# A change to a kernel

A Trainium2 kernel in raw Bass. Each change is traced through the code before it is run; then its result is given, and at the end why.

## The inputs

From the reference program:

~~~python
kernel_name = 'mk_metaformer_d1_conv_nchw256_r4_e2d788'
_drawn_inputs = setup_inputs
def setup_inputs(seed: int=0):
    np.random.seed(seed)
    _w = jnp.asarray
    def _rec_inputs():
        import jax
        import jax.numpy as jnp
        _gk = jax.random.key(seed)
        x = -0.000125 + 0.9999 * jax.random.normal(jax.random.fold_in(_gk, 1), (32, 64, 16, 16), jnp.float32)
        return x
    x = _rec_inputs()
    def _L0_conv_setup():
        import jax, jax.numpy as jnp
        import numpy as np
        _E2M1_GRID = np.array([0.0, 0.5, 1.0, 1.5, 2.0, 3.0, 4.0, 6.0], dtype=np.float32)
        _E2M1_MIDS = np.array([0.25, 0.75, 1.25, 1.75, 2.5, 3.5, 5.0], dtype=np.float32)
        _BLOCK = 16
        def fake_quant_nvfp4(t):
            shape = t.shape
            v = t.reshape(-1, _BLOCK)
            amax = jnp.max(jnp.abs(v), axis=-1, keepdims=True)
            exp = jnp.ceil(jnp.log2(jnp.maximum(amax, jnp.float32(1e-30)) / 6.0))
            scale = jnp.where(amax > 0, jnp.exp2(exp), jnp.float32(1.0))
            u = v / scale
            a = jnp.abs(u)
            grid = jnp.asarray(_E2M1_GRID, dtype=t.dtype)
            mids = jnp.asarray(_E2M1_MIDS, dtype=t.dtype)
            idx = jnp.digitize(a, mids)
            q = jnp.sign(u) * grid[idx]
            return (q * scale).reshape(shape)
        key = jax.random.key(seed)
        kx, kw = jax.random.split(key)
        x = jax.random.normal(kx, (32, 64, 16, 16), dtype=jnp.float32)
        w = jax.random.normal(kw, (64, 64, 3, 3), dtype=jnp.float32) * 0.05
        return {'x': x, 'w': w}
    _L0_conv_all = _L0_conv_setup()
    _L0_conv_in = {k: v for k, v in _L0_conv_all.items() if k in ('w',)}
    del _L0_conv_all
    def _L0_ffn_setup():
        import jax, jax.numpy as jnp
        import numpy as np
        B, T, D, H, E = (16, 1024, 64, 128, 8)
        key = jax.random.key(seed)
        ks = jax.random.split(key, 5)
        x = jax.random.normal(ks[0], (B, T, D), dtype=jnp.float32)
        gate_w = jax.random.normal(ks[1], (D, E), dtype=jnp.float32) * 0.02
        gate_b = jnp.zeros((E,), dtype=jnp.float32)
        W1 = jax.random.normal(ks[2], (E, D, H), dtype=jnp.float32) * 0.02
        b1 = jnp.zeros((E, H), dtype=jnp.float32)
        W2 = jax.random.normal(ks[3], (E, H, D), dtype=jnp.float32) * 0.02
        b2 = jnp.zeros((E, D), dtype=jnp.float32)
        return {'x': x, 'gate_w': gate_w, 'gate_b': gate_b, 'W1': W1, 'b1': b1, 'W2': W2, 'b2': b2}
    _L0_ffn_all = _L0_ffn_setup()
    _L0_ffn_in = {k: v for k, v in _L0_ffn_all.items() if k in ('gate_w', 'gate_b', 'W1', 'b1', 'W2', 'b2')}
    del _L0_ffn_all
    return {'x': x, 'L0_conv_w': _L0_conv_in['w'], 'L0_ffn_gate_w': _L0_ffn_in['gate_w'], 'L0_ffn_gate_b': _L0_ffn_in['gate_b'], 'L0_ffn_W1': _L0_ffn_in['W1'], 'L0_ffn_b1': _L0_ffn_in['b1'], 'L0_ffn_W2': _L0_ffn_in['W2'], 'L0_ffn_b2': _L0_ffn_in['b2']}
def setup_inputs(seed=0):
    import zlib
    import numpy as np
    out = dict(_drawn_inputs(seed))
    spreads = {'L0_ffn_gate_b': (0.0, 0.666), 'L0_ffn_b1': (0.0, 0.8), 'L0_ffn_b2': (0.0, 0.592)}
    factors = {'L0_ffn_gate_w': 5.115, 'L0_ffn_W1': 8.0, 'L0_ffn_W2': 8.0}
    for name, (base, spread) in spreads.items():
        noise = np.random.default_rng([zlib.crc32(name.encode()), seed]).standard_normal(out[name].shape)
        drawn = base * np.exp(spread * noise) if base else spread * noise
        out[name] = jnp.asarray(drawn.astype(out[name].dtype))
    for name, factor in factors.items():
        out[name] = (out[name] * factor).astype(out[name].dtype)
    return out
~~~

## The kernel

This version passes the check below. Parts that the changes do not touch are left out, as marked.

~~~python
import concourse.bass as bass
from concourse import mybir
from contextlib import ExitStack
IMAGES, CH, SIDE = 32, 64, 16
PIX = SIDE * SIDE
EXPERTS, HIDDEN = 8, 128
TAPS = 9
PAIRS = IMAGES // 2
NCH = 8
COLS = PAIRS * PIX
W = COLS // NCH
TILES = W // 128
GROUPS = 2 * TILES
CTOK = GROUPS * 128
BLK = 16
PAD = SIDE + 2
HALF_IN = CH // 2
WBLK = HALF_IN * TAPS // BLK
# ... lines 19 to 21 left out
H_PAIR = [0, 1, 2, 0, 1, 2, 0, 1]
G2_LAG = 2
EXP_MASK = 0x7F800000
MANT_TOP = 0x00400000
SIGN_BIT = -0x80000000
ABS_MASK = 0x7FFFFFFF
MAGIC = 1.5 * 2.0 ** 22
ONE_BITS_2 = 0x7F000000
BELOW_4_3 = 1.33333325386047363281
AMAX_FLOOR = 1e-30
WSCALE = 2.0 ** 13
E2M1_MIDS = (5.0, 3.5, 2.5, 1.75, 1.25, 0.75, 0.25)
def program(nc, x, conv_w, gate_w, gate_b, W1, b1, W2, b2, out):
    fp32, fp16, bf16 = mybir.dt.float32, mybir.dt.float16, mybir.dt.bfloat16
    i32, u32 = mybir.dt.int32, mybir.dt.uint32
    ALU, ACT, AX = mybir.AluOpType, mybir.ActivationFunctionType, mybir.AxisListType
    ds = bass.ds
# ... lines 39 to 42 left out
    W2_d = W2.rearrange("e h d -> h e d")
    row_of = lambda v: v.rearrange("(a n) -> a n", a=1)
    ctx = ExitStack()
    with ctx:
        def sb(name, shape, dt=fp32):
            return ctx.enter_context(nc.sbuf_tensor(name, shape, dt))
        def sem(name):
            return ctx.enter_context(nc.semaphore(name))
        x_sb = sb("x_sb", [128, COLS])
        x2 = sb("x2", [128, COLS])
        work = sb("work", [128, COLS])
        p_sb = work[:, :].rearrange("p (k n) -> p k n", k=P_RING)
        xn = sb("xn", [128, COLS])
        qpad = sb("qpad", [128, PAIRS, PAD, PAD], bf16)
        hl = sb("hl", [128, NCH, GROUPS, 2, CH], fp16)
        xT = sb("xT", [128, NCH * CTOK], fp16)
        ssum = sb("ssum", [128, NCH, GROUPS])
        std = sb("std", [128, NCH, GROUPS])
        rstd = sb("rstd", [128, NCH, GROUPS])
        amax = sb("amax", [128, W // BLK])
        bscale = sb("bscale", [128, W // BLK])
        logit = sb("logit", [128, NCH, GROUPS, EXPERTS])
        lmax = sb("lmax", [128, NCH, GROUPS])
        ex = sb("ex", [128, NCH, GROUPS, EXPERTS])
        lcur = sb("lcur", [128, GROUPS, EXPERTS])
        top = sb("top", [128, GROUPS, 8])
        topi = sb("topi", [128, GROUPS, 8], u32)
        esum = sb("esum", [128, GROUPS])
        rsum = sb("rsum", [128, GROUPS])
        sel1 = sb("sel1", [128, GROUPS, EXPERTS])
        sel2 = sb("sel2", [128, GROUPS, EXPERTS])
        sel = sb("sel", [128, GROUPS, EXPERTS])
        picked = sb("picked", [128, GROUPS, EXPERTS])
        gate = sb("gate", [128, EXPERTS, GROUPS])
        gateT = sb("gateT", [EXPERTS * GROUPS, 128])
        gate8 = sb("gate8", [128, CTOK])
        grow = sb("grow", [1, EXPERTS * CTOK])
        gbc = sb("gbc", [128, EXPERTS, CTOK])
        o_sb = sb("o_sb", [128, 2, W])
# ... lines 82 to 84 left out
        stack_id = sb("stack_id", [128, CH], bf16)
        iota_i = sb("iota_i", [128, GROUPS, EXPERTS], i32)
        iota_e = sb("iota_e", [128, GROUPS, EXPERTS])
        eps1 = sb("eps1", [128, 1])
        eps2 = sb("eps2", [128, 1])
        NW = EXPERTS * HIDDEN
        w_raw = sb("w_raw", [128, NW + EXPERTS])
        scratch = gbc[:, :, :].rearrange("p e n -> p (e n)")
        w_sc = scratch[:, 0:NW + EXPERTS]
        w_hi = sb("w_hi", [128, NW + EXPERTS], fp16)
        w_lo = sb("w_lo", [128, NW + EXPERTS], fp16)
# ... lines 96 to 100 left out
        w2_sb = sb("w2_sb", [128, EXPERTS, CH])
        b1_raw = sb("b1_raw", [EXPERTS, HIDDEN])
        b1_sb = sb("b1_sb", [128, EXPERTS])
        b2_sb = sb("b2_sb", [128, CH])
        gb_row = sb("gb_row", [1, EXPERTS])
        gb_sb = sb("gb_sb", [128, EXPERTS])
        cw = sb("cw", [128, HALF_IN * TAPS])
        CWN = HALF_IN * TAPS
        cw_u, cw_a, cw_n, cw_m = (scratch[:, 2 * NW + k * CWN:2 * NW + (k + 1) * CWN] for k in range(4))
        cw_max = sb("cw_max", [128, WBLK])
        cw_pow = sb("cw_pow", [128, WBLK])
        cw_inv = sb("cw_inv", [128, WBLK])
        cw_scale = sb("cw_scale", [128, WBLK])
        cw_x = sb("cw_x", [128, TAPS, 2, 2, HALF_IN], bf16)
        cw_bd = sb("cw_bd", [128, TAPS, 2, CH], bf16)
        ps = ctx.enter_context(nc.psum_tensor("ps", [128, 8 * W], fp32))
        ACC, SPARE = 6, 7
        CWT = (NCH - 2) * W
        B1T = NCH * W - 128
        x_in = [sem(f"x_in{c}") for c in range(NCH)]
        w_in = sem("w_in")
        cw_in = sem("cw_in")
        w2_in = sem("w2_in")
        b_in = sem("b_in")
# ... lines 125 to 131 stand in the diff
        w_hi_ready = sem("w_hi_ready")
# ... lines 133 to 138 stand in the diff
        b1T_ready = sem("b1T_ready")
        b1_ready = sem("b1_ready")
        dve_link = sem("dve_link")
        cent1 = sem("cent1")
# ... lines 143 to 151 stand in the diff
        cent2 = sem("cent2")
# ... lines 153 to 158 stand in the diff
        hlT_ready = sem("hlT_ready")
        xT_ready = sem("xT_ready")
        logits_done = sem("logits_done")
        z_ready = sem("z_ready")
        exp_ready = sem("exp_ready")
        gate_ready = sem("gate_ready")
        gateT_done = sem("gateT_done")
        gateT_ready = sem("gateT_ready")
        gate8_zero = sem("gate8_zero")
# ... lines 168 to 178 left out
        def wait_alone(eng, *waits):
            held = []
            for k, (_, v) in enumerate(waits):
                if not isinstance(v, int):
# ... lines 183 to 188 left out
            for (s, _), v in zip(waits, held):
                eng.wait_ge(s, v)
        def bank(b, n=W):
            return ps[:, ds(b * W, n)]
        def by_group(ap):
            return ap.rearrange("p (g c) -> p g c", c=CH)
        @block.sync
        def _(sp):
            for c in range(NCH):
                sp.dma_start(x_sb[:, c * W:(c + 1) * W].rearrange("p (q n) -> p q n", n=PIX),
                             x_d[:, 2 * c:2 * c + 2, :]).then_inc(x_in[c], 16)
            def gate_rows(c):
                wait_alone(sp, (gateT_ready, c + 1))
                if not (isinstance(c, int) and c == 0):
                    wait_alone(sp, (gbc_ready, UNITS * c))
                sp.dma_start(grow[0:1, :], gateT[:, :]).then_inc(grow_in, 16)
                if not (isinstance(c, int) and c == 0):
                    wait_alone(sp, (g2_done, UNITS * (c - 1) + 1))
                sp.dma_start(gate8[0:EXPERTS, :], gateT[:, :]).then_inc(gate8_in, 16)
            def store(c, slot):
# ... lines 209 to 215 stand in the diff
                for s in range(2):
                    store(2 * i + s, s)
                    gate_rows(2 * i + s + 2)
            store(NCH - 2, 0)
            store(NCH - 1, 1)
            for s in range(2):
                sp.wait_ge(o_stored[s], 16 * (NCH // 2))
        @block.gpsimd
        def _(pool):
            count = [0]
            def link(ins):
                count[0] += 1
                ins.then_inc(pool_link, 1)
                pool.wait_ge(pool_link, count[0])
            pool.memset(center[:, :], 0.0)
            pool.memset(identf[:, :], 0.0)
            link(pool.memset(identh[:, :], 0.0))
            pool.memset(center[0:CH, 0:CH], -1.0 / CH)
            link(pool.memset(center[CH:128, CH:128], -1.0 / CH))
            diag = dict(compare_op=ALU.not_equal, base=0, pattern=[[-1, 128]], channel_multiplier=1)
            pool.affine_select(out=center[:, :], in_=center[:, :], fill=1.0 - 1.0 / CH, **diag).then_inc(const_ready, 1)
            pool.affine_select(out=identf[:, :], in_=identf[:, :], fill=1.0, **diag).then_inc(const_ready, 1)
            pool.affine_select(out=identh[:, :], in_=identh[:, :], fill=1.0, **diag).then_inc(const_ready, 1)
            link(pool.memset(stack_id[:, :], 0.0))
            link(pool.affine_select(out=stack_id[:, :], in_=stack_id[:, :], fill=1.0, compare_op=ALU.not_equal,
                                    base=0, pattern=[[-1, CH]], channel_multiplier=1))
            pool.affine_select(out=stack_id[:, :], in_=stack_id[:, :], fill=1.0, compare_op=ALU.not_equal,
                               base=-CH, pattern=[[-1, CH]], channel_multiplier=1).then_inc(const_ready, 1)
            pool.memset(eps1[:, :], LN1_EPS)
# ... lines 245 to 252 stand in the diff
                               w_raw[:, 0:NW].rearrange("p (e h) -> p e h", e=EXPERTS),
                               w_inv[:, 0:EXPERTS].unsqueeze(2).to_broadcast([128, EXPERTS, HIDDEN]), ALU.mult)
            pool.tensor_tensor(w_sc[:, NW:NW + EXPERTS], w_raw[:, NW:NW + EXPERTS],
                               w_inv[:, EXPERTS:EXPERTS + 1].to_broadcast([128, EXPERTS]), ALU.mult).then_inc(w_sc_ready, 1)
            pool.wait_ge(w_hi_ready, 1)
            pool.tensor_tensor(w_lo[:, :], w_sc[:, :], w_hi[:, :], ALU.subtract).then_inc(w_lo_ready, 1)
            pool.wait_ge(b_in, 64)
# ... lines 260 to 266 stand in the diff
                                   ALU.subtract).then_inc(q_ready, 1)
            with pool.Fori(0, NCH) as c:
                pool.wait_ge(xh_ready, c + 1)
                pool.tensor_tensor(hl[:, ds(c, 1), :, 1, :].rearrange("p z (r t) c -> p (z t) r c", r=2),
                                   xn[:, ds(c * W, W)].rearrange("p (t r c) -> p t r c", r=2, c=CH),
                                   hl[:, ds(c, 1), :, 0, :].rearrange("p z (r t) c -> p (z t) r c", r=2),
                                   ALU.subtract).then_inc(xl_ready, 1)
            def broadcast_gates(c):
                pool.wait_ge(grow_in, 16 * (c + 1))
                for e in range(EXPERTS):
                    if not (isinstance(c, int) and c == 0):
# ... lines 278 to 280 left out
            with pool.Fori(1, NCH) as c:
                broadcast_gates(c)
        @block.scalar
        def _(act):
            for half in range(2):
                act.dma_start(cw[half * CH:(half + 1) * CH, :], cw_d[half, :, :]).then_inc(cw_in, 16)
# ... lines 287 to 298 stand in the diff
            def deviation(c, summed, eps, ready):
                act.wait_ge(summed, c + 1)
# ... lines 301 to 306 stand in the diff
                deviation(c - 1, ss1, eps1, std1)
            deviation(NCH - 1, ss1, eps1, std1)
            act.wait_ge(w_sc_ready, 1)
            act.activation(w_hi[:, :], w_sc[:, :], ACT.Copy).then_inc(w_hi_ready, 1)
            act.wait_ge(b1T_ready, 1)
            act.activation(b1_sb[:, :], ps[:, B1T:B1T + EXPERTS], ACT.Copy).then_inc(b1_ready, 1)
            act.wait_ge(cwT_ready, 1)
            act.wait_ge(cwx_zero, 1)
            for r in range(2):
                lanes = slice(r * CH, (r + 1) * CH)
# ... lines 317 to 327 stand in the diff
                               xn[:, ds(c * W, W)].rearrange("p (t r c) -> p t r c", r=2, c=CH), ACT.Copy).then_inc(xh_ready, 1)
            def take_xT(c):
                act.wait_ge(hlT_ready, c + 1)
                act.activation(xT[:, ds(c * CTOK, CTOK)], ps[:, :].bitcast(fp16)[:, ds(c * CTOK, CTOK)], ACT.Copy).then_inc(xT_ready, 1)
# ... lines 332 to 346 stand in the diff
                if not (isinstance(c, int) and c == 0):
                    act.wait_ge(grow_in, 16 * c)
                    act.wait_ge(gate8_in, 16 * c)
                act.activation(gateT[:, :], ps[0:EXPERTS * GROUPS, SPARE * W:SPARE * W + 128], ACT.Copy).then_inc(gateT_ready, 1)
            def gelus(c, last=False):
                for u in range(UNITS):
# ... lines 353 to 361 stand in the diff
        @block.vector
        def _(dve):
            count = [0]
            base = [0]
            def link(ins, stand=False):
                count[0] += 1
                ins.then_inc(dve_link, 1)
                if stand:
                    wait_alone(dve, (dve_link, base[0] + count[0]))
                else:
                    dve.wait_ge(dve_link, base[0] + count[0])
            def loop(first, last, per, body):
                start = count[0]
                with dve.Fori(first, last) as c:
                    base[0], count[0] = (c - first) * per + start, 0
# ... lines 377 to 386 stand in the diff
            link(dve.tensor_reduce(cw_max[:, :], blocks(cw), AX.X, ALU.max, apply_absolute_value=True))
            link(dve.tensor_scalar(cw_max[:, :], cw_max[:, :], AMAX_FLOOR, BELOW_4_3, ALU.max, ALU.mult))
            link(dve.tensor_scalar(cw_pow[:, :].bitcast(i32), cw_max[:, :].bitcast(i32), EXP_MASK, None, ALU.bitwise_and))
            link(dve.tensor_scalar(cw_inv[:, :].bitcast(i32), cw_pow[:, :].bitcast(i32), -1.0, float(ONE_BITS_2), ALU.mult, ALU.add))
# ... lines 391 to 432 stand in the diff
            link(dve.tensor_scalar(w_inv[:, :].bitcast(i32), w_pow[:, :].bitcast(i32), -1.0, float(ONE_BITS_2), ALU.mult, ALU.add))
# ... lines 434 to 460 stand in the diff
                l = logit[:, ds(c, 1), :, :].rearrange("p z g e -> p (z g) e")
                link(dve.scalar_tensor_tensor(l, ps[:, ds(c * W, GROUPS * EXPERTS)].rearrange("p (g e) -> p g e", e=EXPERTS),
                                              w_back[:, EXPERTS:EXPERTS + 1],
                                              gb_sb[:, :].unsqueeze(1).to_broadcast([128, GROUPS, EXPERTS]), ALU.mult, ALU.add))
                m = lmax[:, ds(c, 1), :].rearrange("p z g -> p (z g)")
# ... lines 466 to 472 stand in the diff
                for g in groups:
                    last = dve.max(top[:, g, :], lcur[:, g, :])
                link(last, stand=True)
            def route_index(groups):
# ... lines 477 to 492 stand in the diff
                                  wide_e(rsum[:, :].unsqueeze(2)), ALU.mult).then_inc(gate_ready, 1)
            def weigh(c, u):
                n = UNITS * c + u
                dve.wait_ge(gelu_done, n + 1)
                dve.wait_ge(gbc_ready, n + 1)
                if not (isinstance(n, int) and n < P_RING):
                    dve.wait_ge(g2_done, n - P_RING + 1)
                dve.tensor_tensor(p_sb[:, u % P_RING, :], bank(2 * H_PAIR[u], 2 * W), gbc[:, u, :],
                                  ALU.mult).then_inc(p_ready, 1)
            def finish(c, slot, stored):
                dve.wait_ge(g2_done, UNITS * (c + 1))
                if stored is not None:
                    dve.wait_ge(o_stored[slot], stored)
                dve.tensor_tensor(o_sb[:, slot, :], bank(ACC), x2[:, ds(c * W, W)], ALU.add).then_inc(o_ready, 1)
            def ffn(c, slot_before, stored, route=True, first=False):
                for u in range(UNITS):
# ... lines 509 to 527 stand in the diff
            start = count[0]
            with dve.Fori(1, (NCH - 2) // 2) as i:
                base[0], count[0] = (i - 1) * (2 * PER) + start, 0
                for s in range(2):
                    ffn(2 * i + 1 + s, s, 16 * i)
                assert count[0] == 2 * PER, count[0]
            base[0], count[0] = 0, start + 2 * PER * ((NCH - 2) // 2 - 1)
            ffn(NCH - 1, 0, 16 * (NCH // 2 - 1), route=False)
            finish(NCH - 1, 1, 16 * (NCH // 2 - 1))
        @block.tensor
        def _(pe):
            pe.wait_ge(const_ready, 5)
            def center_chunk(c, src, done):
                for t in range(TILES):
                    col = c * W + t * 128
                    last = pe.matmul(ps[:, col:col + 128], src[:, col:col + 128], center[:, :], start=True, stop=True)
                last.then_inc(done, 1)
# ... lines 545 to 547 left out
            for c in range(NCH):
                if c == NCH - 2:
                    pe.wait_ge(xn1_ready, NCH)
                    pe.wait_ge(cwx_ready, 1)
                    for k in range(TAPS):
                        last = pe.matmul(ps[:, CWT + k * CH:CWT + (k + 1) * CH],
                                         cw_x[:, k, :, :, :].rearrange("p a b c -> p (a b c)"), stack_id[:, :],
                                         start=True, stop=True)
                    last.then_inc(cwT_ready, 1)
                    pe.wait_ge(b_in, 64)
                    pe.transpose(ps[:, B1T:B1T + EXPERTS], b1_raw[:, :], identf[0:EXPERTS, 0:EXPERTS]).then_inc(b1T_ready, 1)
                    pe.wait_ge(cwbd_ready, 2)
                    pe.wait_ge(b1_ready, 1)
                pe.wait_ge(xn1_ready, c + 1)
                for t in range(TILES):
                    col = c * W + t * 128
                    last = pe.transpose(ps[:, col:col + 128], xn[:, col:col + 128], identf[:, :])
                last.then_inc(xnT_ready, 1)
            with pe.Fori(0, NCH) as c:
                pe.wait_ge(q_ready, c + 1)
                for k in range(TAPS):
                    last = pe.matmul(bank(c), cw_bd[:, k, :, :].rearrange("p r o -> p (r o)"),
                                     qpad[:, ds(2 * c, 2), k // 3:k // 3 + SIDE, k % 3:k % 3 + SIDE],
                                     start=(k == 0), stop=(k == TAPS - 1))
                last.then_inc(conv_done, 1)
            for c in range(NCH):
                pe.wait_ge(x2_ready, c + 1)
                center_chunk(c, x2, cent2)
            def transpose_halves(c):
                pe.wait_ge(xl_ready, c + 1)
                for g in range(GROUPS):
                    col = c * CTOK + g * 128
                    last = pe.transpose(ps[:, :].bitcast(fp16)[:, col:col + 128],
                                        hl[:, c, g, :, :].rearrange("p z c -> p (z c)"), identh[:, :])
                last.then_inc(hlT_ready, 1)
            def logits(c):
                pe.wait_ge(xT_ready, c + 1)
                for g in range(GROUPS):
                    for wgt in (w_hi, w_lo):
                        last = pe.matmul(ps[:, c * W + g * EXPERTS:c * W + (g + 1) * EXPERTS],
                                         xT[:, c * CTOK + g * 128:c * CTOK + (g + 1) * 128], wgt[:, NW:NW + EXPERTS],
                                         start=(wgt is w_hi), stop=(wgt is w_lo))
                last.then_inc(logits_done, 1)
            pe.wait_ge(w_lo_ready, 1)
            for c in range(NCH):
                transpose_halves(c)
                if c >= 2:
                    logits(c - 2)
            logits(NCH - 2)
            logits(NCH - 1)
# ... lines 598 to 603 stand in the diff
                             gate[:, :, :].rearrange("p e g -> p (e g)"), identf[:, :]).then_inc(gateT_done, 1)
            def first_product(c, u):
                if isinstance(c, int) and c == 0:
                    if u < 3:
                        pe.wait_ge(z_ready, 2 * (u + 1))
                    else:
# ... lines 610 to 614 left out
                for w_half in (w_hi, w_lo):
                    for r in range(2):
                        last = pe.matmul(bank(2 * H_PAIR[u] + r), w_half[:, u * HIDDEN:(u + 1) * HIDDEN],
                                         xT[:, ds(c * CTOK + r * W, W)], start=(w_half is w_hi), stop=(w_half is w_lo))
                last.then_inc(g1_done, 1)
            def second_product(c, u):
                if u == 0:
# ... lines 622 to 627 stand in the diff
                pe.wait_ge(p_ready, UNITS * c + u + 1)
                for r in range(2):
                    last = pe.matmul(ps[r * CH:(r + 1) * CH, ACC * W:(ACC + 1) * W], w2_sb[:, u, :],
                                     p_sb[:, u % P_RING, r * W:(r + 1) * W], start=False, stop=(u == UNITS - 1))
                last.then_inc(g2_done, 1)
# ... lines 633 to 646 stand in the diff
            ffn(NCH - 1, route=False)
            for u in range(UNITS - G2_LAG, UNITS):
                second_product(NCH - 1, u)
def kernel(x, L0_conv_w, L0_ffn_gate_w, L0_ffn_gate_b, L0_ffn_W1, L0_ffn_b1, L0_ffn_W2, L0_ffn_b2):
    import numpy as np
    import concourse.bacc as bacc
# ... lines 653 to 655 left out
    given = dict(x=x, conv_w=L0_conv_w, gate_w=L0_ffn_gate_w, gate_b=L0_ffn_gate_b,
                 W1=L0_ffn_W1, b1=L0_ffn_b1, W2=L0_ffn_W2, b2=L0_ffn_b2)
# ... lines 658 to 661 left out
    program(nc, out=out, **aps)
    result = run_bass_kernel_spmd(nc, [arrays], core_ids=[0])
    return result.results[0]["out"]
~~~

## The check

Each version is built for the chip and then run in the instruction-level simulator with its race detector on. The run must end, and the outputs must be finite and agree with the reference within bounds. A version can fail by a data race, a semaphore race, a deadlock, NaN or inf, wrong values, a read of memory that it has not written, or a refusal by the build. The simulator fills memory that was never written with NaN and refuses most reads of bytes that still belong to an earlier tile. The race detector takes semaphore waits and drains, with what follows from them, as order. Queue order serves between TensorE's matmuls and transposes, except in the row-tile case below; on another engine it does not order a compute instruction's write after an earlier compute instruction's read, whatever the distance. It also counts as data races, when nothing orders them, two engines on one PSUM bank and 32-partition quadrant, reads included; two matmuls from different row tiles of one tiling mode into one bank and quadrant; and two Pool instructions in which different Q7 cores both read or both write the same 16 partitions, the cores being counted from each operand's start partition. A wait on an engine's compute instruction covers its earlier compute instructions. Most reads of SBUF or PSUM bytes last written under another tensor's name are refused, padding included.

## Change 1, to the kernel above

~~~diff
--- before.py
+++ after.py
@@ -125,7 +125,7 @@
         const_ready = sem("const_ready")
         pool_link = sem("pool_link")
         border_zero = sem("border_zero")
-        waits_amax = sem("w_amax_ready")
+        w_amax_ready = sem("w_amax_ready")
         w_gmax_ready = sem("w_gmax_ready")
         w_inv_ready = sem("w_inv_ready")
         w_sc_ready = sem("w_sc_ready")
@@ -133,6 +133,8 @@
         w_lo_ready = sem("w_lo_ready")
         gb_ready = sem("gb_ready")
         cwx_zero = sem("cwx_zero")
+        cw_abs_ready = sem("cw_abs_ready")
+        cw_level_ready = sem("cw_level_ready")
         cwx_ready = sem("cwx_ready")
         cwT_ready = sem("cwT_ready")
         cwbd_ready = sem("cwbd_ready")
@@ -143,9 +145,15 @@
         sq1 = sem("sq1")
         ss1 = sem("ss1")
         std1 = sem("std1")
+        rstd1 = sem("rstd1")
         xn1_ready = sem("xn1_ready")
         xnT_ready = sem("xnT_ready")
+        block_max = sem("block_max")
+        block_bound = sem("block_bound")
+        block_magic = sem("block_magic")
+        exponent_ready = sem("exponent_ready")
         magic_ready = sem("magic_ready")
+        biased_ready = sem("biased_ready")
         q_ready = sem("q_ready")
         conv_done = sem("conv_done")
         x2_ready = sem("x2_ready")
@@ -153,6 +161,7 @@
         sq2 = sem("sq2")
         ss2 = sem("ss2")
         std2 = sem("std2")
+        rstd2 = sem("rstd2")
         xn2_ready = sem("xn2_ready")
         xh_ready = sem("xh_ready")
         xl_ready = sem("xl_ready")
@@ -209,7 +218,11 @@
                 wait_alone(sp, (o_ready, c + 1))
                 sp.dma_start(out_d[:, ds(2 * c, 2), :],
                              o_sb[:, slot, :].rearrange("p (q n) -> p q n", n=PIX)).then_inc(o_stored[slot], 16)
-            sp.wait_ge(gate8_zero, 1)
+            sp.dma_start(b1_raw[:, :], b1).then_inc(b_in, 16)
+            sp.dma_start(gb_row[0:1, :], row_of(gate_b)).then_inc(b_in, 16)
+            sp.dma_start(w2_sb[:, :, :], W2_d).then_inc(b_in, 16)
+            sp.wait_ge(gate8_zero, 2)
+            sp.dma_start(b2_sb[0:EXPERTS, :], b2).then_inc(b_in, 16)
             gate_rows(0)
             gate_rows(1)
             with sp.Fori(0, (NCH - 2) // 2) as i:
@@ -245,8 +258,22 @@
             pool.memset(eps2[:, :], LN2_EPS)
             link(pool.iota(iota_i[:, :, :], pattern=[[0, GROUPS], [1, EXPERTS]], base=0, channel_multiplier=0))
             pool.tensor_copy(iota_e[:, :, :], iota_i[:, :, :]).then_inc(const_ready, 1)
-            pool.wait_ge(waits_amax, 1)
+            pool.memset(cw_bd[:, :, :, :].rearrange("p a b c -> p (a b c)").bitcast(fp32), 0.0)
+            pool.memset(cw_x[:, :, :, :, :].rearrange("p a b c d -> p (a b c d)").bitcast(fp32), 0.0).then_inc(cwx_zero, 1)
+            pool.wait_ge(cw_abs_ready, 1)
+            link(pool.tensor_scalar(cw_n[:, :], cw_a[:, :], E2M1_MIDS[0], 2.0, ALU.is_ge, ALU.mult))
+            link(pool.scalar_tensor_tensor(cw_m[:, :], cw_a[:, :], E2M1_MIDS[1], cw_n[:, :], ALU.is_ge, ALU.add))
+            link(pool.scalar_tensor_tensor(cw_n[:, :], cw_a[:, :], E2M1_MIDS[2], cw_m[:, :], ALU.is_ge, ALU.add))
+            pool.wait_ge(w_amax_ready, 1)
             pool.partition_all_reduce(w_gmax[:, :], w_amax[:, :], 128, bass.bass_isa.ReduceOp.max).then_inc(w_gmax_ready, 1)
+            link(pool.tensor_tensor(cw_m[:, :], cw_n[:, :], cw_n[:, :], ALU.add))
+            src, dst = cw_m, cw_n
+            for mid in E2M1_MIDS[3:]:
+                last = pool.scalar_tensor_tensor(dst[:, :], cw_a[:, :], mid, src[:, :], ALU.is_ge, ALU.add)
+                src, dst = dst, src
+                if mid != E2M1_MIDS[-1]:
+                    link(last)
+            last.then_inc(cw_level_ready, 1)
             pool.memset(qpad[:, :, :, :].rearrange("p a b c -> p (a b c)").bitcast(fp32), 0.0).then_inc(border_zero, 1)
             pool.wait_ge(w_inv_ready, 1)
             pool.tensor_tensor(w_sc[:, 0:NW].rearrange("p (e h) -> p e h", e=EXPERTS),
@@ -260,7 +287,7 @@
             pool.partition_broadcast(gb_sb[:, :], gb_row[0:1, :], 128).then_inc(gb_ready, 1)
             pool.wait_ge(border_zero, 1)
             with pool.Fori(0, NCH) as c:
-                pool.wait_ge(magic_ready, c + 1)
+                pool.wait_ge(biased_ready, c + 1)
                 pool.tensor_tensor(qpad[:, ds(2 * c, 2), 1:SIDE + 1, 1:SIDE + 1],
                                    work[:, ds(c * W, W)].rearrange("p (q h w) -> p q h w", q=2, h=SIDE),
                                    xn[:, ds(c * W, W)].rearrange("p (q h w) -> p q h w", q=2, h=SIDE),
@@ -287,12 +314,8 @@
             for half in range(2):
                 act.dma_start(w_raw[half * CH:(half + 1) * CH, 0:NW].rearrange("p (e h) -> p e h", e=EXPERTS),
                               W1_d).then_inc(w_in, 16)
+            for half in range(2):
                 act.dma_start(w_raw[half * CH:(half + 1) * CH, NW:NW + EXPERTS], gate_w).then_inc(w_in, 16)
-            act.dma_start(b1_raw[:, :], b1).then_inc(b_in, 16)
-            act.dma_start(gb_row[0:1, :], row_of(gate_b)).then_inc(b_in, 16)
-            act.wait_ge(gate8_zero, 2)
-            act.dma_start(b2_sb[0:EXPERTS, :], b2).then_inc(b_in, 16)
-            act.dma_start(w2_sb[:, :, :], W2_d).then_inc(b_in, 16)
             def square(c, centered, squared):
                 act.wait_ge(centered, c + 1)
                 act.activation(work[:, ds(c * W, W)], bank(c), ACT.Square).then_inc(squared, 1)
@@ -301,6 +324,7 @@
                 act.activation(std[:, ds(c, 1), :], ssum[:, ds(c, 1), :], ACT.Sqrt, bias=eps[:, 0:1],
                                scale=1.0 / CH).then_inc(ready, 1)
             act.wait_ge(const_ready, 5)
+            act.activation(std[:, 0, 0:1], eps1[:, 0:1], ACT.Sqrt)
             square(0, cent1, sq1)
             with act.Fori(1, NCH) as c:
                 square(c, cent1, sq1)
@@ -317,11 +341,6 @@
                 last = act.activation(cw_bd[lanes, :, r, :],
                                       ps[lanes, CWT:CWT + TAPS * CH].rearrange("p (k o) -> p k o", k=TAPS), ACT.Copy)
                 last.then_inc(cwbd_ready, 1)
-            square(0, cent2, sq2)
-            with act.Fori(1, NCH) as c:
-                square(c, cent2, sq2)
-                deviation(c - 1, ss2, eps2, std2)
-            deviation(NCH - 1, ss2, eps2, std2)
             def high_half(c):
                 act.wait_ge(xn2_ready, c + 1)
                 act.activation(hl[:, ds(c, 1), :, 0, :].rearrange("p z (r t) c -> p (z t) r c", r=2),
@@ -332,15 +351,18 @@
             def exponential(c):
                 act.wait_ge(z_ready, c + 1)
                 act.activation(ex[:, ds(c, 1), :, :], ex[:, ds(c, 1), :, :], ACT.Exp).then_inc(exp_ready, 1)
-            high_half(0)
-            high_half(1)
-            high_half(2)
-            with act.Fori(3, NCH) as c:
-                high_half(c)
-                take_xT(c - 3)
-            for c in range(NCH - 3, NCH):
-                take_xT(c)
-            with act.Fori(0, NCH) as c:
+            for step in range(NCH + 6):
+                if step < NCH:
+                    square(step, cent2, sq2)
+                if 0 <= step - 1 < NCH:
+                    deviation(step - 1, ss2, eps2, std2)
+                if 0 <= step - 3 < NCH:
+                    high_half(step - 3)
+                if 0 <= step - 5 < NCH:
+                    take_xT(step - 5)
+                if step >= NCH + 2:
+                    exponential(step - NCH - 2)
+            for c in range(4, NCH):
                 exponential(c)
             def take_gateT(c):
                 act.wait_ge(gateT_done, c + 1)
@@ -353,9 +375,10 @@
                     act.wait_ge(g1_done, UNITS * c + u + 1)
                     h = bank(2 * H_PAIR[u], 2 * W)
                     act.activation(h, h, ACT.Gelu, bias=b1_sb[:, u:u + 1], scale=w_back[:, u:u + 1]).then_inc(gelu_done, 1)
-                    if u == 5 and not last:
+                    if u == 6 and not last:
                         take_gateT(c + 1)
             take_gateT(0)
+            act.activation(std[:, 0, 0:1], eps1[:, 0:1], ACT.Gelu)
             with act.Fori(0, NCH - 1) as c:
                 gelus(c)
             gelus(NCH - 1, last=True)
@@ -377,10 +400,6 @@
                     body(c)
                     assert count[0] == per, count[0]
                 base[0], count[0] = 0, start + per * (last - first)
-            dve.memset(cw_x[:, :, :, :, :].rearrange("p a b c d -> p (a b c d)").bitcast(fp32), 0.0)
-            dve.memset(cw_bd[:, :, :, :].rearrange("p a b c -> p (a b c)").bitcast(fp32), 0.0).then_inc(cwx_zero, 1)
-            dve.memset(gate8[:, :], 0.0).then_inc(gate8_zero, 1)
-            dve.memset(b2_sb[:, :], 0.0).then_inc(gate8_zero, 1)
             dve.wait_ge(cw_in, 32)
             blocks = lambda t: t[:, :].rearrange("p (b k) -> p b k", k=BLK)
             wide = lambda t: t[:, :].unsqueeze(2).to_broadcast([128, WBLK, BLK])
@@ -391,42 +410,41 @@
             dve.tensor_scalar(cw_scale[:, :], cw_pow[:, :], 0.125, None, ALU.mult)
             link(dve.tensor_scalar(cw_inv[:, :], cw_inv[:, :], 4.0, None, ALU.mult))
             link(dve.tensor_tensor(blocks(cw_u), blocks(cw), wide(cw_inv), ALU.mult))
-            link(dve.tensor_scalar(cw_a[:, :].bitcast(i32), cw_u[:, :].bitcast(i32), ABS_MASK, None, ALU.bitwise_and))
-            link(dve.tensor_scalar(cw_n[:, :], cw_a[:, :], E2M1_MIDS[0], 2.0, ALU.is_ge, ALU.mult))
-            link(dve.scalar_tensor_tensor(cw_m[:, :], cw_a[:, :], E2M1_MIDS[1], cw_n[:, :], ALU.is_ge, ALU.add))
-            link(dve.scalar_tensor_tensor(cw_n[:, :], cw_a[:, :], E2M1_MIDS[2], cw_m[:, :], ALU.is_ge, ALU.add))
-            link(dve.tensor_scalar(cw_m[:, :], cw_n[:, :], 2.0, None, ALU.mult))
-            src, dst = cw_m, cw_n
-            for mid in E2M1_MIDS[3:]:
-                link(dve.scalar_tensor_tensor(dst[:, :], cw_a[:, :], mid, src[:, :], ALU.is_ge, ALU.add))
-                src, dst = dst, src
+            dve.tensor_scalar(cw_a[:, :].bitcast(i32), cw_u[:, :].bitcast(i32), ABS_MASK, None,
+                              ALU.bitwise_and).then_inc(cw_abs_ready, 1)
             dve.tensor_scalar(cw_u[:, :].bitcast(i32), cw_u[:, :].bitcast(i32), SIGN_BIT, None, ALU.bitwise_and)
-            link(dve.tensor_scalar(blocks(cw_a), blocks(src), 1.0, None, ALU.mult))
-            link(dve.tensor_tensor(blocks(dst), blocks(cw_a), wide(cw_scale), ALU.mult))
-            link(dve.tensor_tensor(cw_a[:, :].bitcast(i32), dst[:, :].bitcast(i32), cw_u[:, :].bitcast(i32), ALU.bitwise_or))
-            for half in range(2):
-                lanes = slice(half * CH, (half + 1) * CH)
-                for r in range(2):
-                    last = dve.tensor_copy(cw_x[lanes, :, r, half, :],
-                                           cw_a[lanes, :].rearrange("p (i k) -> p k i", k=TAPS))
-            last.then_inc(cwx_ready, 1)
             dve.wait_ge(w_in, 64)
             dve.tensor_reduce(w_amax[:, 0:EXPERTS], w_raw[:, 0:NW].rearrange("p (e h) -> p e h", e=EXPERTS), AX.X,
                               ALU.max, apply_absolute_value=True)
             dve.tensor_reduce(w_amax[:, EXPERTS:EXPERTS + 1], w_raw[:, NW:NW + EXPERTS], AX.X,
-                              ALU.max, apply_absolute_value=True).then_inc(waits_amax, 1)
+                              ALU.max, apply_absolute_value=True).then_inc(w_amax_ready, 1)
+            dve.memset(gate8[:, :], 0.0).then_inc(gate8_zero, 1)
+            dve.memset(b2_sb[:, :], 0.0).then_inc(gate8_zero, 1)
             def wide_groups(t, c):
                 return t[:, ds(c, 1), :].rearrange("p z g -> p (z g)").unsqueeze(2).to_broadcast([128, GROUPS, CH])
             def reduce_squares(c, squared, summed):
                 dve.wait_ge(squared, c + 1)
                 dve.tensor_reduce(ssum[:, ds(c, 1), :].rearrange("p z g -> p (z g)"),
                                   by_group(work[:, ds(c * W, W)]), AX.X, ALU.add).then_inc(summed, 1)
-            def normalise(c, deviations, ready):
+            def invert(c, deviations, inverted):
                 dve.wait_ge(deviations, c + 1)
-                link(dve.reciprocal(rstd[:, ds(c, 1), :], std[:, ds(c, 1), :]))
+                dve.reciprocal(rstd[:, ds(c, 1), :], std[:, ds(c, 1), :]).then_inc(inverted, 1)
+            def normalise(c, inverted, ready):
+                dve.wait_ge(inverted, c + 1)
                 dve.tensor_tensor(by_group(xn[:, ds(c * W, W)]), by_group(bank(c)), wide_groups(rstd, c),
                                   ALU.mult).then_inc(ready, 1)
-            loop(0, NCH, 0, lambda c: reduce_squares(c, sq1, ss1))
+            def layernorm(squared, summed, deviations, inverted, ready):
+                reduce_squares(0, squared, summed)
+                reduce_squares(1, squared, summed)
+                invert(0, deviations, inverted)
+                with dve.Fori(2, NCH) as c:
+                    normalise(c - 2, inverted, ready)
+                    reduce_squares(c, squared, summed)
+                    invert(c - 1, deviations, inverted)
+                normalise(NCH - 2, inverted, ready)
+                invert(NCH - 1, deviations, inverted)
+                normalise(NCH - 1, inverted, ready)
+            layernorm(sq1, ss1, std1, rstd1, xn1_ready)
             dve.wait_ge(w_gmax_ready, 1)
             link(dve.tensor_scalar(w_gmax[:, :], w_gmax[:, :], AMAX_FLOOR, None, ALU.max))
             link(dve.tensor_scalar(w_pow[:, :].bitcast(i32), w_gmax[:, :].bitcast(i32), EXP_MASK, None, ALU.bitwise_and))
@@ -434,27 +452,65 @@
             dve.tensor_scalar(w_back[:, :], w_pow[:, :], 1.0 / WSCALE, None, ALU.mult)
             link(dve.tensor_scalar(w_inv[:, :], w_inv[:, :], WSCALE, None, ALU.mult))
             dve.engine_nop().then_inc(w_inv_ready, 1)
-            loop(0, NCH, 1, lambda c: normalise(c, std1, xn1_ready))
-            def magic(c):
+            dve.wait_ge(cw_level_ready, 1)
+            levels = cw_m
+            link(dve.tensor_tensor(blocks(cw_a), blocks(levels), wide(cw_scale), ALU.mult))
+            link(dve.tensor_tensor(cw_n[:, :].bitcast(i32), cw_a[:, :].bitcast(i32), cw_u[:, :].bitcast(i32), ALU.bitwise_or))
+            dve.wait_ge(cwx_zero, 1)
+            for half in range(2):
+                lanes = slice(half * CH, (half + 1) * CH)
+                for r in range(2):
+                    last = dve.tensor_copy(cw_x[lanes, :, r, half, :],
+                                           cw_n[lanes, :].rearrange("p (i k) -> p k i", k=TAPS))
+            last.then_inc(cwx_ready, 1)
+            blk = lambda a: a.rearrange("p (b k) -> p b k", k=BLK)
+            def block_maxima(c):
                 dve.wait_ge(xnT_ready, c + 1)
-                blk = lambda a: a.rearrange("p (b k) -> p b k", k=BLK)
-                cols = ds(c * W, W)
-                m = xn[:, cols]
-                link(dve.tensor_reduce(amax[:, :], blk(bank(c)), AX.X, ALU.max, apply_absolute_value=True))
-                link(dve.tensor_scalar(amax[:, :], amax[:, :], AMAX_FLOOR, BELOW_4_3 * 2.0 ** 20, ALU.max, ALU.mult))
-                link(dve.tensor_scalar(bscale[:, :].bitcast(i32), amax[:, :].bitcast(i32), EXP_MASK, MANT_TOP,
-                                       ALU.bitwise_and, ALU.bitwise_or))
-                link(dve.tensor_scalar(m.bitcast(i32), bank(c).bitcast(i32), EXP_MASK, None, ALU.bitwise_and))
-                link(dve.scalar_tensor_tensor(blk(m), blk(m), MAGIC, bscale[:, :].unsqueeze(2).to_broadcast([128, W // BLK, BLK]),
-                                              ALU.mult, ALU.max))
-                dve.tensor_tensor(work[:, cols], bank(c), m, ALU.add).then_inc(magic_ready, 1)
-            loop(0, NCH, 5, magic)
+                dve.tensor_reduce(amax[:, :], blk(bank(c)), AX.X, ALU.max, apply_absolute_value=True).then_inc(block_max, 1)
+            def exponents(c):
+                dve.tensor_scalar(xn[:, ds(c * W, W)].bitcast(i32), bank(c).bitcast(i32), EXP_MASK, None,
+                                  ALU.bitwise_and).then_inc(exponent_ready, 1)
+            def block_bounds(c):
+                dve.wait_ge(block_max, c + 1)
+                dve.tensor_scalar(amax[:, :], amax[:, :], AMAX_FLOOR, BELOW_4_3 * 2.0 ** 20,
+                                  ALU.max, ALU.mult).then_inc(block_bound, 1)
+            def block_magics(c):
+                dve.wait_ge(block_bound, c + 1)
+                dve.tensor_scalar(bscale[:, :].bitcast(i32), amax[:, :].bitcast(i32), EXP_MASK, MANT_TOP,
+                                  ALU.bitwise_and, ALU.bitwise_or).then_inc(block_magic, 1)
+            def magics(c):
+                dve.wait_ge(block_magic, c + 1)
+                dve.wait_ge(exponent_ready, c + 1)
+                m = blk(xn[:, ds(c * W, W)])
+                dve.scalar_tensor_tensor(m, m, MAGIC, bscale[:, :].unsqueeze(2).to_broadcast([128, W // BLK, BLK]),
+                                         ALU.mult, ALU.max).then_inc(magic_ready, 1)
+            def bias(c):
+                dve.wait_ge(magic_ready, c + 1)
+                dve.tensor_tensor(work[:, ds(c * W, W)], bank(c), xn[:, ds(c * W, W)], ALU.add).then_inc(biased_ready, 1)
+            block_maxima(0)
+            exponents(0)
+            block_bounds(0)
+            block_magics(0)
+            block_maxima(1)
+            magics(0)
+            exponents(1)
+            with dve.Fori(1, NCH - 1) as c:
+                block_bounds(c)
+                bias(c - 1)
+                block_magics(c)
+                block_maxima(c + 1)
+                magics(c)
+                exponents(c + 1)
+            block_bounds(NCH - 1)
+            bias(NCH - 2)
+            block_magics(NCH - 1)
+            magics(NCH - 1)
+            bias(NCH - 1)
             def residual(c):
                 dve.wait_ge(conv_done, c + 1)
                 dve.tensor_tensor(x2[:, ds(c * W, W)], bank(c), x_sb[:, ds(c * W, W)], ALU.add).then_inc(x2_ready, 1)
             loop(0, NCH, 0, residual)
-            loop(0, NCH, 0, lambda c: reduce_squares(c, sq2, ss2))
-            loop(0, NCH, 1, lambda c: normalise(c, std2, xn2_ready))
+            layernorm(sq2, ss2, std2, rstd2, xn2_ready)
             dve.wait_ge(gb_ready, 1)
             def shifted_logits(c):
                 dve.wait_ge(logits_done, c + 1)
@@ -466,7 +522,8 @@
                 link(dve.tensor_reduce(m, l, AX.X, ALU.max))
                 dve.tensor_tensor(ex[:, ds(c, 1), :, :].rearrange("p z g e -> p (z g) e"), l,
                                   m.unsqueeze(2).to_broadcast([128, GROUPS, EXPERTS]), ALU.subtract).then_inc(z_ready, 1)
-            loop(0, NCH, 2, shifted_logits)
+            for c in range(3):
+                shifted_logits(c)
             def route_copy(c):
                 link(dve.tensor_copy(lcur[:, :, :], logit[:, ds(c, 1), :, :].rearrange("p z g e -> p (z g) e")), stand=True)
             def route_max(groups):
@@ -477,16 +534,19 @@
                 for g in groups:
                     last = dve.max_index(topi[:, g, :], top[:, g, :], lcur[:, g, :])
                 link(last)
+            wide_e = lambda a: a.to_broadcast([128, GROUPS, EXPERTS])
+            def ex_of(c):
+                return ex[:, ds(c, 1), :, :].rearrange("p z g e -> p (z g) e")
+            def route_sum(c):
+                dve.wait_ge(exp_ready, c + 1)
+                dve.tensor_reduce(esum[:, :], ex_of(c), AX.X, ALU.add)
+            def route_select():
+                dve.tensor_tensor(sel1[:, :, :], iota_e[:, :, :], wide_e(topi[:, :, 0:1]), ALU.is_equal)
+                dve.reciprocal(rsum[:, :], esum[:, :])
+                link(dve.tensor_tensor(sel2[:, :, :], iota_e[:, :, :], wide_e(topi[:, :, 1:2]), ALU.is_equal))
             def route_gates(c):
-                e = ex[:, ds(c, 1), :, :].rearrange("p z g e -> p (z g) e")
-                wide_e = lambda a: a.to_broadcast([128, GROUPS, EXPERTS])
-                dve.wait_ge(exp_ready, c + 1)
-                dve.tensor_reduce(esum[:, :], e, AX.X, ALU.add)
-                dve.tensor_tensor(sel1[:, :, :], iota_e[:, :, :], wide_e(topi[:, :, 0:1]), ALU.is_equal)
-                link(dve.tensor_tensor(sel2[:, :, :], iota_e[:, :, :], wide_e(topi[:, :, 1:2]), ALU.is_equal))
-                dve.reciprocal(rsum[:, :], esum[:, :])
                 link(dve.tensor_tensor(sel[:, :, :], sel1[:, :, :], sel2[:, :, :], ALU.add))
-                link(dve.tensor_tensor(picked[:, :, :], e, sel[:, :, :], ALU.mult))
+                link(dve.tensor_tensor(picked[:, :, :], ex_of(c), sel[:, :, :], ALU.mult))
                 if not (isinstance(c, int) and c == 0):
                     dve.wait_ge(gateT_done, c)
                 dve.tensor_tensor(gate[:, :, :].rearrange("p e g -> p g e"), picked[:, :, :],
@@ -509,19 +569,30 @@
                     weigh(c, u)
                     if u == G2_LAG - 1 and not first:
                         finish(c - 1, slot_before, stored)
-                    if route:
-                        if u == 0:
-                            route_copy(c + 1)
-                            route_max(range(GROUPS))
-                        if u == 2:
-                            route_index(range(GROUPS))
-                        if u == 3:
-                            route_gates(c + 1)
+                    if route and u == 0:
+                        route_copy(c + 1)
+                        route_sum(c + 1)
+                    if route and u == 1:
+                        route_max(range(GROUPS // 2))
+                    if route and u == 2:
+                        route_max(range(GROUPS // 2, GROUPS))
+                    if route and u == 3:
+                        route_index(range(GROUPS))
+                    if route and u == 4:
+                        route_select()
+                    if route and u == 5:
+                        route_gates(c + 1)
             route_copy(0)
             route_max(range(GROUPS))
+            shifted_logits(3)
             route_index(range(GROUPS))
+            shifted_logits(4)
+            route_sum(0)
+            route_select()
             route_gates(0)
-            PER = 6
+            for c in range(5, NCH):
+                shifted_logits(c)
+            PER = 7
             ffn(0, None, None, first=True)
             ffn(1, 0, None)
             ffn(2, 1, None)
@@ -598,6 +669,7 @@
             def transpose_gates(c):
                 if isinstance(c, int) and c == 0:
                     pe.wait_ge(gate_ready, 1)
+                    pe.wait_ge(z_ready, NCH)
                 else:
                     wait_alone(pe, (gate_ready, c + 1), (gateT_ready, c))
                 pe.transpose(ps[0:EXPERTS * GROUPS, SPARE * W:SPARE * W + 128],
@@ -622,6 +694,8 @@
                     pe.wait_ge(gate8_in, 16 * (c + 1))
                     if not (isinstance(c, int) and c == 0):
                         pe.wait_ge(o_ready, c)
+                    if isinstance(c, int) and c == 0:
+                        pe.wait_ge(z_ready, ACC + 1)
                     for r in range(2):
                         pe.matmul(ps[r * CH:(r + 1) * CH, ACC * W:(ACC + 1) * W], b2_sb[:, :], gate8[:, r * W:(r + 1) * W],
                                   start=True, stop=False)
@@ -633,14 +707,14 @@
             def ffn(c, route=True, first=False):
                 for u in range(UNITS):
                     first_product(c, u)
+                    if first and u == 0:
+                        transpose_gates(0)
                     if u >= G2_LAG:
                         second_product(c, u - G2_LAG)
                     elif not first:
                         second_product(c - 1, u - G2_LAG + UNITS)
-                    if u == 5 and route:
+                    if u == 6 and route:
                         transpose_gates(c + 1)
-            pe.wait_ge(z_ready, NCH)
-            transpose_gates(0)
             ffn(0, first=True)
             with pe.Fori(1, NCH - 1) as c:
                 ffn(c)
~~~

### Trace

1. Hunks in diff order.
 - Semaphores: `waits_amax` renamed; `cw_abs_ready`, `cw_level_ready`, `rstd1/2`, `block_max`, `block_bound`, `block_magic`, `exponent_ready`, `biased_ready` added.
 - SP: issues the `b1`, `gate_b`, `W2` and `b2` loads; waits `gate8_zero` for 2.
 - Pool: zeroes `cw_bd` and `cw_x`, does the level count in `cw_n`/`cw_m`; its quantise loop waits `biased_ready`.
 - ACT: loses those loads, gains two one-column activations on `std`, merges the second norm, `hl`, `xT` and exp into one stepped loop; `take_gateT` moves to u == 6.
 - DVE: `cw` chain split with Pool; `layernorm` pipelined; `magic` split into six stages over `amax`, `bscale`, `xn`, `work`; routing spread over units, PER 6 to 7.
 - PE: `transpose_gates(0)` moves into `ffn(0)`, with new `z_ready` waits.

2. SP loads. `b_in` receives four increments of 16, so 64, which Pool and PE wait for. Does `b2` land after the zeroing? `sp.wait_ge(gate8_zero, 2)` follows both DVE memsets, `gate8` and `b2_sb`. Those stand before `layernorm`, behind only `cw_in`, `w_in` and links. No cycle; closed by that wait.

3. Pool level count. Each of the first three instructions is linked. `cw_m = cw_n + cw_n` is linked. `E2M1_MIDS[3:]` has four mids: m to n, n to m, m to n, n to m, so the result is in `cw_m`, and DVE uses `levels = cw_m`. The values match the old doubling. `cw_a` is waited for by `cw_abs_ready`. Closed. The Trainium skill does not say whether Pool accepts these compare forms; nothing printed refuses them.

4. DVE `cw` head. The lines are
 `dve.tensor_scalar(cw_a..., cw_u..., ABS_MASK, ...).then_inc(cw_abs_ready, 1)`
 `dve.tensor_scalar(cw_u..., cw_u..., SIGN_BIT, ...)`.
 The first reads all of `cw_u`; the second overwrites it in place. Previously the first was inside `link(...)`, which made DVE wait for its completion, and many linked steps came between. Now `cw_abs_ready` is waited for by Pool only. Does anything on DVE order the overwrite after the read? No wait stands between the two lines. The check states that queue order outside TensorE does not order a write after an earlier read. The two accesses cover the same 288 columns on 128 partitions. This is an unordered pair on every schedule.

5. Rest of that chain. `cw_u` is written unlinked and read much later by the `bitwise_or`; the `link`s after `w_gmax_ready` cover it. DVE writes `cw_a` from `levels` after `cw_level_ready`, which covers Pool's reads of `cw_a`. It writes `cw_n` after a link, Pool's reads of `cw_n` being covered too. `cw_x` is written after `cwx_zero`. These close.

6. `layernorm`. DVE order is reduce 0, reduce 1, invert 0, then for c = 2: normalise 0, reduce 2, invert 1; the last trip c = 7 does normalise 5, reduce 7, invert 6; then normalise 6, invert 7, normalise 7. Counts are c + 1 for each semaphore. `normalise` waits `rstd1` at c + 1, the increment of its own reciprocal. ACT squares c and takes deviation c - 1, needing `ss1` at c; no cycle. Bank c is read by ACT before `std1`, which precedes DVE's read, so the two engines are apart there.

7. The ACT one-column write: `std[:, 0, 0:1]` by `Sqrt` precedes `square(0)`; `deviation(0)` waits `ss1`, which follows `sq1`, which covers that write. The later `Gelu` write follows `take_gateT(0)`, whose `gateT_done` follows `gate_ready` and so DVE's read of `std`. Closed.

8. The block stages. Trip zero: `block_maxima(0)` writes `amax`, `block_bounds(0)` waits `block_max` 1 and updates `amax`, `block_magics(0)` waits `block_bound` 1 and reads `amax` into `bscale`. Next comes `block_maxima(1)`, which waits `xnT_ready` 2 and writes the single-buffered `amax`. Is that write after the read by `block_magics(0)`? `block_magic` is first waited for in `magics(0)`, after `block_maxima(1)`. `xnT_ready` comes from PE, whose inputs `xn1_ready` precede all of these. Nothing orders the pair. In the loop, c = 1 to 6, `block_magics(c)` and then `block_maxima(c + 1)` repeat it; the last trip has the same shape. A second write-after-read pair.

9. `bscale` by contrast: `magics(c - 1)` reads it; `bias(c - 1)` waits `magic_ready` at c before `block_magics(c)` writes. Ordered. `xn` chunks are distinct; `magics` waits `exponent_ready`, `bias` waits `magic_ready`, and Pool waits `biased_ready`. These close.

10. Second-half ACT loop. `square(step)` to `take_xT(step - 5)`, then exponentials 0 to 3 at steps 10 to 13 and 4 to 7 after. DVE produces `z_ready` 1 to 5 before `route_sum(0)` needs `exp_ready` 1; DVE then finishes 5 to 7. No cycle.

11. Routing: links per unit sequence are copy 1, max 2, index 1, select 1, gates 2, totalling 7 = PER. `esum` is written at u == 0 and read in `route_select` after links; the reciprocal's output is covered by the following link.

12. PE: `first_product(0, 0)` waits `z_ready` 2 for banks 0 and 1; `transpose_gates(0)` waits 8, covering bank 7; the bias product waits `ACC + 1` = 7 for bank 6. DVE reaches all eight without PE's `ffn(0)`. Closed.

13. Weighing. The pairs in steps 4 and 8 are both write-after-read on DVE with no wait that orders them, independent of timing. The `cw_u` pair is met first, early in the weight preparation; the `amax` pair follows later. No deadlock or value fault was found, and in-order execution would probably even give right numbers, but the detector counts a pair such as the one in step 8. The forecast is a data race on SBUF, first at `cw_u`.

Verdict before the run: it fails with a data race (chance of passing: 6 in 100).

### Result

The version was refused by the build.

~~~text
ValueError: I-191: Engine Pool is invalid for TensorScalarPtr instruction. Must be DVE. A scalar_tensor_tensor runs only on the Vector engine (DVE), and the compiler refuses the program. Use nc.vector.scalar_tensor_tensor
  line 736, in kernel: program(nc, out=out, **aps)
  line 236, in program: @block.gpsimd
  line 265, in _: link(pool.scalar_tensor_tensor(cw_m[:, :], cw_a[:, :], E2M1_MIDS[1], cw_n[:, :], ALU.is_ge, ALU.add))
~~~

## Trying a fix

The message names line 265, the Pool `scalar_tensor_tensor` into `cw_m`: that form runs only on DVE. The change moved the counting from DVE to Pool with its instructions, so line 265, the next one into `cw_n` and the four passes of the `E2M1_MIDS[3:]` loop are all refused. Step 3 asked and passed on. A repair can keep the count on Pool: a `tensor_scalar` compare, linked, then a `tensor_tensor` add. `cw` can hold the comparison, since DVE's last read of it is linked before `cw_abs_ready`. The refusal also hides unordered DVE pairs, mended here: `cw_u` (step 4), `amax` (step 8) and, against step 11, `esum`: in the prologue `route_sum(0)` writes it and `route_select()` reads it with no link between.

~~~diff
--- before.py
+++ after.py
@@ -263,6 +263,9 @@
             pool.wait_ge(cw_abs_ready, 1)
             link(pool.tensor_scalar(cw_n[:, :], cw_a[:, :], E2M1_MIDS[0], 2.0, ALU.is_ge, ALU.mult))
-            link(pool.scalar_tensor_tensor(cw_m[:, :], cw_a[:, :], E2M1_MIDS[1], cw_n[:, :], ALU.is_ge, ALU.add))
-            link(pool.scalar_tensor_tensor(cw_n[:, :], cw_a[:, :], E2M1_MIDS[2], cw_m[:, :], ALU.is_ge, ALU.add))
+            def add_level(dst, src, mid):
+                link(pool.tensor_scalar(cw[:, :], cw_a[:, :], mid, 1.0, ALU.is_ge, ALU.mult))
+                return pool.tensor_tensor(dst[:, :], cw[:, :], src[:, :], ALU.add)
+            link(add_level(cw_m, cw_n, E2M1_MIDS[1]))
+            link(add_level(cw_n, cw_m, E2M1_MIDS[2]))
             pool.wait_ge(w_amax_ready, 1)
             pool.partition_all_reduce(w_gmax[:, :], w_amax[:, :], 128, bass.bass_isa.ReduceOp.max).then_inc(w_gmax_ready, 1)
@@ -270,5 +273,5 @@
             src, dst = cw_m, cw_n
             for mid in E2M1_MIDS[3:]:
-                last = pool.scalar_tensor_tensor(dst[:, :], cw_a[:, :], mid, src[:, :], ALU.is_ge, ALU.add)
+                last = add_level(dst, src, mid)
                 src, dst = dst, src
                 if mid != E2M1_MIDS[-1]:
@@ -413,4 +416,5 @@
             dve.tensor_scalar(cw_a[:, :].bitcast(i32), cw_u[:, :].bitcast(i32), ABS_MASK, None,
                               ALU.bitwise_and).then_inc(cw_abs_ready, 1)
+            dve.wait_ge(cw_abs_ready, 1)
             dve.tensor_scalar(cw_u[:, :].bitcast(i32), cw_u[:, :].bitcast(i32), SIGN_BIT, None, ALU.bitwise_and)
             dve.wait_ge(w_in, 64)
@@ -466,4 +470,6 @@
             blk = lambda a: a.rearrange("p (b k) -> p b k", k=BLK)
             def block_maxima(c):
+                if not (isinstance(c, int) and c == 0):
+                    dve.wait_ge(block_magic, c)
                 dve.wait_ge(xnT_ready, c + 1)
                 dve.tensor_reduce(amax[:, :], blk(bank(c)), AX.X, ALU.max, apply_absolute_value=True).then_inc(block_max, 1)
@@ -543,6 +549,6 @@
             def route_select():
                 dve.tensor_tensor(sel1[:, :, :], iota_e[:, :, :], wide_e(topi[:, :, 0:1]), ALU.is_equal)
+                link(dve.tensor_tensor(sel2[:, :, :], iota_e[:, :, :], wide_e(topi[:, :, 1:2]), ALU.is_equal))
                 dve.reciprocal(rsum[:, :], esum[:, :])
-                link(dve.tensor_tensor(sel2[:, :, :], iota_e[:, :, :], wide_e(topi[:, :, 1:2]), ALU.is_equal))
             def route_gates(c):
                 link(dve.tensor_tensor(sel[:, :, :], sel1[:, :, :], sel2[:, :, :], ALU.add))
~~~

No Pool `scalar_tensor_tensor` remains, and the six adds keep the same levels, ending in `cw_m`. Each write of `cw` follows a linked read. The new DVE waits count increments issued earlier on DVE, so they cannot deadlock; `block_magic` stands at c when `block_maxima(c)` waits for c. Routing still has 7 links. The remaining risk is a later build refusal, perhaps of Pool's compare, or an unordered pair resting on a left-out line. Chance of passing: 77 in 100.

The patched version passed the check.

The run confirms that the build accepts the separate `tensor_scalar` compare and `tensor_tensor` add on Pool and that the whole patched version passes; it was not run on a chip. The patch cures the refusal and keeps the count on Pool, at the price of six more Pool instructions. The three ordering hunks were not tested apart, so their need is not proven by a run. The count did not have to stay on Pool for the build's sake: the message itself points to the Vector engine, and returning the six instructions there would also have met the rule. The patch keeps the count on Pool because the change set out to move it there.

## Why change 1 failed

The deciding rule comes from the build's message: a `scalar_tensor_tensor` runs only on the Vector engine (DVE). Before the change these lines stood as `dve.scalar_tensor_tensor`, so the engine was what protected them. The `pool.tensor_scalar` just before them passed the builder, and the patch rests on that form.

On a chip. The build refuses this version, so no program exists and nothing reaches a chip.

The trace in hindsight. Step 3 reached the refused lines and closed them with "nothing printed refuses them". It checked values, links and ping-pong buffers, but took the new engine's legality on the absence of a rule. The change itself showed the clue: the calls went from `dve.` to `pool.` with the form unchanged, and no earlier Pool line printed uses it.

By the check's printed rule, the `cw_u` pair of step 4 and the `amax` pair of step 8 are unordered. The build refused the program before the race detector ran, so step 13 named the wrong failure. The patched version orders both.

Step 11 was false for the prologue. There `route_sum(0)` is followed at once by `route_select()`, whose `dve.reciprocal(rsum[:, :], esum[:, :])` reads `esum` with no wait after its write: likely a race (not run). The kernel before the change had that reciprocal behind the `sel2` link, and the patched version puts it there again.

To carry over. When a change moves instructions to another engine, check each instruction form against what that engine accepts, besides tracing values and waits; a `scalar_tensor_tensor` runs only on the Vector engine.
